# A change to a kernel

A Trainium2 kernel in raw Bass for eight cores. Each change is traced through the code before it is run; then its result is given, and at the end why.

## The inputs

From the reference program:

~~~python
kernel_name = 'mk_seq_postln_d1_jaxref_2048_ff2b0a'
def setup_inputs(seed: int = 0):
    np.random.seed(seed)
    _w = jnp.asarray
    def _L0_attn_setup():
        import jax, jax.numpy as jnp
        import numpy as np
        H = 16
        KVH = 4
        D = 128
        HID = 2048
        EPS = 1e-06
        GROUPS = H // KVH
        def elu_plus_one(x):
            return jax.nn.elu(x) + 1.0
        def _repeat_kv(x, b, s):
            x = x.reshape(b, s, KVH, 1, D)
            x = jnp.broadcast_to(x, (b, s, KVH, GROUPS, D))
            return x.reshape(b, s, H * D)
        def _split_heads(x, b, s, nh):
            return x.reshape(b, s, nh, D).transpose(0, 2, 1, 3)
        key = jax.random.key(seed)
        ks = jax.random.split(key, 8)
        s = 0.02
        return {'hidden_states': jax.random.normal(ks[0], (2, 4096, HID), jnp.float32), 'Wq': jax.random.normal(ks[1], (H * D, HID), jnp.float32) * s, 'bq': jnp.zeros((H * D,), jnp.float32), 'Wk': jax.random.normal(ks[2], (KVH * D, HID), jnp.float32) * s, 'bk': jnp.zeros((KVH * D,), jnp.float32), 'Wv': jax.random.normal(ks[3], (KVH * D, HID), jnp.float32) * s, 'bv': jnp.zeros((KVH * D,), jnp.float32), 'Wo': jax.random.normal(ks[4], (HID, H * D), jnp.float32) * s}
    _L0_attn_in = _L0_attn_setup()
    def _L0_ffn_setup():
        import jax, jax.numpy as jnp
        import numpy as np
        D_MODEL = 2048
        D_FF = 8192
        def absmean_quant(w):
            scale = jnp.mean(jnp.abs(w))
            mask = (jnp.abs(w) >= scale * 0.7).astype(w.dtype)
            return jnp.sign(w) * mask
        key = jax.random.key(seed)
        k_x, k_w1, k_w2 = jax.random.split(key, 3)
        x = jax.random.normal(k_x, (4, 4096, D_MODEL), dtype=jnp.float32)
        w1 = jax.random.normal(k_w1, (D_FF, D_MODEL), dtype=jnp.float32)
        b1 = jnp.zeros((D_FF,), dtype=jnp.float32)
        w2 = jax.random.normal(k_w2, (D_MODEL, D_FF), dtype=jnp.float32)
        b2 = jnp.zeros((D_MODEL,), dtype=jnp.float32)
        return {'x': x, 'w1': w1, 'b1': b1, 'w2': w2, 'b2': b2}
    _L0_ffn_in = _L0_ffn_setup()
    _d = {
        "L0_attn_hidden_states": _L0_attn_in["hidden_states"],
        "L0_attn_Wq": _L0_attn_in["Wq"],
        "L0_attn_bq": _L0_attn_in["bq"],
        "L0_attn_Wk": _L0_attn_in["Wk"],
        "L0_attn_bk": _L0_attn_in["bk"],
        "L0_attn_Wv": _L0_attn_in["Wv"],
        "L0_attn_bv": _L0_attn_in["bv"],
        "L0_attn_Wo": _L0_attn_in["Wo"],
        "L0_ffn_w1": _L0_ffn_in["w1"],
        "L0_ffn_b1": _L0_ffn_in["b1"],
        "L0_ffn_w2": _L0_ffn_in["w2"],
        "L0_ffn_b2": _L0_ffn_in["b2"],
    }
    _x0 = _d["L0_attn_hidden_states"]
    _d["L0_attn_hidden_states"] = jax.random.normal(jax.random.fold_in(jax.random.key(seed), 1), (4, 4096, 2048), dtype=_x0.dtype)
    del _x0
    return _d
~~~

## The kernel

This version passes the check below. Parts that the changes do not touch are left out, as marked.

~~~python
import contextlib
import numpy as np
import concourse.bass as bass
import concourse.mybir as mybir
from concourse.bass_utils import run_bass_kernel_spmd
F32 = mybir.dt.float32
BF16 = mybir.dt.bfloat16
FP8 = mybir.dt.float8e4
AF = mybir.ActivationFunctionType
ALU = mybir.AluOpType
EPS_ATTN = 1e-6
EPS_LN = 1e-5
# ... lines 13 to 16 left out
KB = 1024
NSC = 32
# ... lines 19 to 51 stand in the diff
ITEMS += [(c, g) for c in range(2, NCH) for g in range(4)]
# ... lines 53 to 64 stand in the diff
    es = contextlib.ExitStack()
    def din(name, shape):
        return nc.dram_tensor(name, shape, F32, kind="ExternalInput").ap()
# ... lines 68 to 73 left out
    w1h = din("w1h", [64, 128, 2048])
# ... lines 75 to 77 left out
    bv = din("bv", [128, 512])
    b1 = din("b1", [128, 64])
# ... lines 80 to 88 stand in the diff
    RW = nc.alloc_sbuf_tensor("RW", [128, 16384], BF16)
    MA = nc.alloc_sbuf_tensor("MA", [128, 4096], F32)
    MB = nc.alloc_sbuf_tensor("MB", [128, 4096], F32)
# ... lines 92 to 98 stand in the diff
    ident = nc.alloc_sbuf_tensor("ident", [128, 128], BF16).ap()
    kvsb = nc.alloc_sbuf_tensor("kvsb", [128, 512], BF16).ap()
# ... lines 101 to 103 left out
    b1_sb = nc.alloc_sbuf_tensor("b1_sb", [128, 64], F32).ap()
# ... lines 105 to 111 left out
    c_eps_ln = nc.alloc_sbuf_tensor("c_eps_ln", [128, 1], F32).ap()
    PBt = [nc.alloc_psum_tensor(f"PB{i}", [128, 512], F32) for i in range(8)]
    PB = [t.ap() for t in PBt]
# ... lines 115 to 119 left out
    def x_quarter(blk, q):
        base = r3 if blk < 4 else r1
# ... lines 122 to 127 left out
    def stage(j):
        return maf[:, j * 2048:(j + 1) * 2048] if j < 2 else mbf[:, 0:2048]
# ... lines 130 to 163 left out
    def wo_sb(ic, g):
        base, o = (rw, 0) if g < 2 else (r1, 0)
        o += ic * 1024 + (g % 2) * 512
        return base[:, o:o + 512]
    def wo_pair(half, pr):
        base, o = (rw, 0) if half == 0 else (r1, 0)
        return base[:, o + pr * 2048: o + (pr + 1) * 2048]
# ... lines 171 to 174 left out
    x1bf = mbb[:, 6144:8192]
    def w1q_sb(k):
        return mc8[:, (k % 4) * 2048:(k % 4 + 1) * 2048]
    def zt(i):
        return mcf[:, 2048 + (i % 2) * 512: 2048 + (i % 2 + 1) * 512]
    def w2q_sb(s, g, q):
# ... lines 181 to 200 stand in the diff
    def st_all(c):
        return stats[:, (c % 8) * 24:(c % 8 + 1) * 24]
    def sem(name):
        return es.enter_context(nc.semaphore(name))
    def sems(name, n):
        return [sem(f"{name}{i}") for i in range(n)]
    d_bq, d_b1, d_bk, d_bv, d_b2 = [sem(n) for n in ("d_bq", "d_b1", "d_bk", "d_bv", "d_b2")]
    d_wk, d_wv, d_x0 = sems("d_wk", 4), sems("d_wv", 4), sems("d_x0_", 4)
    d_x = sems("d_x", 8)
    d_st = sems("d_st", 3)
    d_h = sems("d_h", 3)
# ... lines 212 to 236 stand in the diff
    N_ST = [sum(w_slot(b) == j for b in range(NW_FULL)) for j in range(3)]
    def w_tile(i):
        return w1h[i] if i < 64 else w2h[(i - 64) // 16, (i - 64) % 16]
    def w_half(u):
        return w_tile(NW_FULL + u // 2)[:, (u % 2) * 1024:(u % 2 + 1) * 1024]
# ... lines 242 to 247 left out
    def sync_program(e):
        e.dma_start(out=bk1bc, in_=bk).then_inc(d_bk, 16)
        e.dma_start(out=bvbc, in_=bv).then_inc(d_bv, 16)
# ... lines 251 to 256 stand in the diff
            e.dma_start(out=stage(w_slot(i)), in_=w_tile(i)).then_inc(d_st[w_slot(i)], 16)
        for i in range(NW_ATT):
            load_w(i)
        e.wait_ge(t_q, 61)
        e.dma_start(out=yslot(0), in_=xres[0]).then_inc(d_yi[0], 16)
        e.dma_start(out=yslot(1), in_=xres[1]).then_inc(d_yi[1], 16)
        load_w(NW_ATT)
        load_w(NW_ATT + 1)
# ... lines 265 to 280 stand in the diff
            elif u == 2:
                e.wait_ge(t_tr, 2 * NCH)
# ... lines 283 to 301 stand in the diff
                e.wait_ge(a_abs, NW_ALL)
# ... lines 303 to 337 stand in the diff
        for q in range(4):
            e.dma_start(out=rw[:, q * 2048:(q + 1) * 2048], in_=wkh[q]).then_inc(d_wk[q], 16)
            e.dma_start(out=x_quarter(0, q), in_=xb[0, q]).then_inc(d_x0[q], 16)
        for q in range(4):
            e.dma_start(out=rw[:, 8192 + q * 2048: 8192 + (q + 1) * 2048],
                        in_=wvh[q]).then_inc(d_wv[q], 16)
        e.memset(ident, 1.0).then_inc(p_id)
        e.wait_ge(p_id, 1)
        e.affine_select(ident, ident, pattern=[[-1, 128]], compare_op=ALU.is_equal, fill=0.0,
                        base=0, channel_multiplier=1).then_inc(p_id)
# ... lines 348 to 361 left out
        for pr in range(8):
            if pr % 4 == 0:
                e.wait_ge(t_q, 55 + 3 * (pr // 4))
            e.dma_start(out=wo_pair(1, pr), in_=woh[1, pr]).then_inc(d_wo[1], 16)
        e.wait_ge(d_b2, 16)
        for c in range(NCH):
            e.wait_ge(v_xb, c + 1)
            e.tensor_tensor(yslot(c), yslot(c), b2bc, ALU.add).then_inc(p_b2)
            e.wait_ge(p_b2, c + 1)
            e.dma_start(out=x1s[c], in_=yslot(c)).then_inc(d_x1[c % 3], 16)
# ... lines 372 to 388 stand in the diff
                        in_=w2q_sb(0, g, q)).then_inc(d_w2s[g % 2], 16)
        def store_z(s, g, c):
            i = s * 32 + g * 8 + c
            e.wait_ge(v_z, i + 1)
# ... lines 393 to 428 left out
    def tensor_program(e):
        def kv_products(sc):
            e.wait_ge(v_sk, sc + 1)
            e.wait_ge(v_sv, sc + 1)
            for h in range(4):
                ins = e.matmul(PB[4 + h][:, 0:129], sk_sb(sc)[:, h * 128:(h + 1) * 128],
# ... lines 435 to 437 left out
        for sc in range(NSC):
            blk, cc = sc // 4, sc % 4
# ... lines 440 to 444 left out
            for dc in range(16):
# ... lines 446 to 448 left out
                ins = e.matmul(PB[sc % 2], xs(blk % 4, dc)[:, cc * 128:(cc + 1) * 128], wk_sb(dc),
# ... lines 450 to 455 left out
            for dc in range(16):
                if sc == 0 and dc % 4 == 0:
                    e.wait_ge(d_wv[dc // 4], 16)
                ins = e.matmul(PB[2 + sc % 2], xs(blk % 4, dc)[:, cc * 128:(cc + 1) * 128], wv_sb(dc),
# ... lines 460 to 476 left out
        for n, (ic, t) in enumerate(QORD):
# ... lines 478 to 481 left out
            for dc in range(16):
                ins = e.matmul(PB[n % 3], wq_sb(ic)[:, dc * 128:(dc + 1) * 128], x_own(t, dc),
# ... lines 484 to 487 left out
        def transposes(c):
            e.wait_ge(v_xb, c + 1)
            if c == 0:
                e.wait_ge(a_l, 64)
                e.wait_ge(p_id, 2)
            for half in range(2):
                if c >= 1:
                    e.wait_ge(a_x1T, 2 * c - 1 + half)
                for j in range(8):
                    dc = half * 8 + j
                    ins = e.transpose(PBb[5 + half][:, j * 128:(j + 1) * 128],
                                      x1bf[:, dc * 128:(dc + 1) * 128], ident)
                ins.then_inc(t_tr)
        def threshold(no, bank):
            e.wait_ge(v_thr, N_THR[no] + no + 2)
            e.matmul(PB[bank][:, 0:1], ones, thr[:, 6:7], start=True, stop=True).then_inc(t_thr)
        for i, (c, g) in enumerate(ITEMS):
# ... lines 505 to 509 left out
            else:
                e.wait_ge(v_y, i - 3)
            if i == 4:
                e.wait_ge(d_wo[1], 128)
            if g == 0 and c % 4 == 0:
                e.wait_ge(v_at, QORD.index((15, c // 4)) + 1)
            for ic in range(16):
                ins = e.matmul(PB[WO_BANK[i % 4]], attn_chunk(c, ic), wo_sb(ic, g),
                               start=(ic == 0), stop=(ic == 15))
            ins.then_inc(t_wo)
            if i < 2:
                qkv(62 + i)
# ... lines 522 to 564 stand in the diff
                    for q in range(16):
                        if P == 0:
                            if s == 0:
# ... lines 568 to 589 stand in the diff
            for q in range(16):
                if c == 0 and q % 4 == 0:
# ... lines 592 to 598 stand in the diff
    def vector_program(e):
        e.memset(c_none, -1.0).then_inc(v_init)
# ... lines 601 to 603 left out
        for sc in range(2):
            e.memset(sv_sb(sc), 1.0).then_inc(v_init)
        e.wait_ge(d_bk, 16)
        e.tensor_scalar(bk1bc, bk1bc, 1.0, None, ALU.add).then_inc(v_init)
        e.wait_ge(d_bq, 16)
        e.tensor_scalar(bq1_sb, bq_sb, 1.0, None, ALU.add).then_inc(v_init)
# ... lines 610 to 612 left out
        for sc in range(NSC):
# ... lines 614 to 646 left out
        def make_threshold(no):
            b = N_THR[no] + no
            if no == 0:
                e.wait_ge(a_abs, 64)
                res = wres[:, 0:64]
                e.tensor_scalar(res, wsum[:, 0:64], -K2048, None, ALU.add).then_inc(v_thr)
            else:
                nf = NW_FULL - 64
                res = wres
                e.wait_ge(a_abs, NW_ALL)
                e.tensor_scalar(res[:, 0:nf], wsum[:, 64:NW_FULL], -K2048, None, ALU.add).then_inc(v_thr)
                e.tensor_scalar(res[:, nf:], wsum[:, NW_FULL:], -K2048 / 2, None, ALU.add).then_inc(v_thr)
# ... lines 659 to 665 stand in the diff
            e.wait_ge(v_thr, b + 4)
            e.tensor_scalar(thr[:, 2 * no:2 * no + 1], thr[:, 2 * no + 1:2 * no + 2], -1.0, None,
                            ALU.mult).then_inc(v_thr)
            e.wait_ge(v_thr, b + 5)
        def ternary(dst, src, no, nb, signal):
            if nb >= 1:
                e.wait_ge(*last_tern[0])
            e.tensor_single_scalar(b8t, src, thr[:, 2 * no:2 * no + 1], ALU.is_le,
                                   saturate=False).then_inc(v_b)
            e.wait_ge(v_b, nb + 1)
            e.scalar_tensor_tensor(dst, src, thr[:, 2 * no + 1:2 * no + 2], b8t,
                                   ALU.is_ge, ALU.subtract, saturate=False).then_inc(signal)
# ... lines 678 to 686 stand in the diff
            r = g * 16 + q
            e.wait_ge(d_st[r % 3], w2_load_no(r))
            if g >= 1:
                if q == 0:
                    e.wait_ge(d_w2s[(g - 1) % 2], 256 * ((g - 1) // 2 + 1))
                if q < 15:
# ... lines 693 to 700 stand in the diff
            c, g = ITEMS[j]
            e.wait_ge(v_y, j + 1)
            e.bn_stats(st(c, g), yslot(c)[:, g * 512:(g + 1) * 512]).then_inc(v_bn)
            if j in ENDS:
                e.wait_ge(v_bn, j + 1)
                if c >= 2:
                    e.wait_ge(a_rs, c - 1)
                e.bn_aggr(mv[:, 2 * (c % 2):2 * (c % 2) + 2], st_all(c)).then_inc(v_ag)
        def finish_chunk(c):
            e.wait_ge(a_rs, c + 1)
            e.tensor_scalar(yslot(c), yslot(c), mv[:, 2 * (c % 2):2 * (c % 2) + 1],
                            rstd[:, c % 2:c % 2 + 1], ALU.subtract, ALU.mult).then_inc(v_x1)
# ... lines 713 to 718 left out
        for i, (c, g) in enumerate(ITEMS):
# ... lines 720 to 725 left out
            e.tensor_tensor(y, PB[WO_BANK[i % 4]], y, ALU.add).then_inc(v_y)
# ... lines 727 to 732 left out
            if i == THR1_ITEM - 1:
                make_threshold(0)
            if i in PRE_ITEM:
# ... lines 736 to 746 stand in the diff
            e.wait_ge(t_z, i + 1)
            e.wait_ge(d_zt[i % 2], 16 * (i // 2 + 1))
            e.tensor_tensor(zt(i), PB[F2_BANK[c // 4][c % 4]], zt(i), ALU.add).then_inc(v_z)
            e.wait_ge(v_z, i + 1)
# ... lines 751 to 756 stand in the diff
            tern_w2(0, q)
        for c in range(4):
            evict_z(0, 0, c)
        for g in range(4):
            if g < 3:
                for q in range(12):
                    tern_w2(g + 1, q)
            for c in range(4, 8):
                evict_z(0, g, c)
            if g < 3:
                for q in range(12, 16):
                    tern_w2(g + 1, q)
# ... lines 769 to 771 left out
        e.wait_ge(v_lt, 8)
        e.wait_ge(a_rs2, 1)
        for c in range(8):
# ... lines 775 to 781 stand in the diff
        for c in range(8):
            i = 56 + c
            e.wait_ge(t_z, i + 1)
            e.wait_ge(d_zb[c % 3], 32 * (c // 3 + 1))
            zg = zbuf(c % 3)[:, 1536:2048]
            e.tensor_tensor(zg, PB[F2_BANK[c // 4][c % 4]], zg, ALU.add).then_inc(v_z)
            e.wait_ge(v_z, i + 1)
            e.bn_stats(st(c, 3), zg).then_inc(v_bz)
            e.wait_ge(v_bz, i + 1)
            e.bn_aggr(mv[:, 2 * c:2 * c + 2], st_all(c)).then_inc(v_lt)
            e.wait_ge(v_lt, 8 + c + 1)
# ... lines 793 to 795 left out
    def scalar_program(e):
# ... lines 797 to 800 left out
        def abs_half(u):
            e.wait_ge(d_h[u % 3], 16 * (u // 3 + 1))
            i = NW_FULL + u
            e.activation(stage_half(u), stage_half(u), AF.Abs, accum_out=wsum[:, i:i + 1]).then_inc(a_abs)
        e.wait_ge(v_init, 6)
        for sc in range(NSC):
# ... lines 807 to 835 left out
        def chunk_rstd(c):
# ... lines 837 to 841 left out
            e.activation(lnv[:, c % 2:c % 2 + 1], mv[:, 2 * (c % 2) + 1:2 * (c % 2) + 2], AF.Ln,
                         bias=c_eps_ln).then_inc(a_ls)
# ... lines 844 to 860 left out
        def rstd_all():
            e.wait_ge(v_lt, 8)
            e.wait_ge(v_x1, NCH)
            e.activation(lnv, mv.rearrange("p (c two) -> p c two", two=2)[:, :, 1], AF.Ln,
                         bias=c_eps_ln).then_inc(a_ls2)
            e.wait_ge(a_ls2, 1)
            e.activation(rstd, lnv, AF.Exp, scale=-0.5).then_inc(a_rs2)
        def load_x1r(s, g, c):
            i = s * 32 + g * 8 + c
            if i == 0:
                for j in range(3):
                    e.wait_ge(d_x1[j], 16 * (6 if j == 0 else 5))
                e.wait_ge(v_thr, N_THR[2])
            if i >= 2:
# ... lines 875 to 907 stand in the diff
                            in_=x1s[8 + c, :, 1536:2048]).then_inc(d_zb[c % 3], 16)
        for c in range(8):
            e.wait_ge(v_lt, 8 + c + 1)
            e.wait_ge(v_ln, 8)
            e.activation(lnv[:, c:c + 1], mv[:, 2 * c + 1:2 * c + 2], AF.Ln, bias=c_eps_ln).then_inc(a_ls2)
            e.wait_ge(a_ls2, 2 + c)
            e.activation(rstd[:, c:c + 1], lnv[:, c:c + 1], AF.Exp, scale=-0.5).then_inc(a_rs2)
# ... lines 915 to 929 left out
def kernel(L0_attn_hidden_states, L0_attn_Wq, L0_attn_bq, L0_attn_Wk,
# ... lines 931 to 951 left out
    for c in range(8):
        b, half = c // 2, c % 2
# ... lines 954 to 966 left out
    for c in range(8):
        b, half = c // 2, c % 2
        outp[b, half * 2048:(half + 1) * 2048, :] = res.results[c]["out"]
    return outp
~~~

## The check

Each version is built for the chip and then run in the instruction-level simulator with its race detector on. The run must end, and the outputs must be finite and agree with the reference within bounds. A version can fail by a data race, a semaphore race, a deadlock, NaN or inf, wrong values, a read of memory that it has not written, or a refusal by the build. The simulator fills memory that was never written with NaN and refuses most reads of bytes that still belong to an earlier tile. The race detector takes semaphore waits and drains, with what follows from them, as order. Queue order serves between TensorE's matmuls and transposes, except in the row-tile case below; on another engine it does not order a compute instruction's write after an earlier compute instruction's read, whatever the distance. It also counts as data races, when nothing orders them, two engines on one PSUM bank and 32-partition quadrant, reads included; two matmuls from different row tiles of one tiling mode into one bank and quadrant; and two Pool instructions in which different Q7 cores both read or both write the same 16 partitions, the cores being counted from each operand's start partition. A wait on an engine's compute instruction covers its earlier compute instructions. Most reads of SBUF or PSUM bytes last written under another tensor's name are refused, padding included.

## Change 1, to the kernel above

~~~diff
--- before.py
+++ after.py
@@ -19,33 +19,30 @@
 NCH = 16
 NFC = 64
 W_KV0 = 6
-NW_KV = 32
-NW_Q = 40
-NW_WO = 24
+NW_KV = 22
+NW_Q = 32
+NW_WO = 14
 NW_ATT = NW_KV + NW_Q
 NW_FULL = NW_ATT + NW_WO
-NW_ALL = NW_FULL + 2 * (128 - NW_FULL)
-NW_HALF = NW_ALL - NW_FULL
+NW_HALF = 2 * (128 - NW_FULL)
+NW_ALL = NW_FULL + NW_HALF
 NW_COL2 = NW_ALL - 64
+NU = 64
+NU_CL = 4
+THR2_QUAD = 58
 def w_behind_kv(sc):
-    if sc < W_KV0:
-        return range(0)
-    a = sc - W_KV0 + max(0, sc - 26)
-    return range(a, a + (2 if sc >= 26 else 1))
+    a = sc - W_KV0
+    return range(a, a + 1) if 0 <= a < NW_KV else range(0)
 def w_behind_q(n):
-    a = NW_KV + n // 2 + (n + 1) // 8
-    return range(a, NW_KV + (n + 1) // 2 + (n + 2) // 8)
+    return range(NW_KV + n // 2, NW_KV + (n + 1) // 2)
 def w_behind_wo(i):
-    if i < 40:
-        return range(NW_ATT + (i + 1) // 2, NW_ATT + (i + 2) // 2)
-    a = NW_ATT + 20 + (i - 44) // 6
-    return range(a, a + 1) if i in (44, 50, 56, 62) else range(0)
-def w_behind_f(k):
-    return range(min(NW_HALF, 3 * k // 2), min(NW_HALF, 3 * (k + 1) // 2))
+    a = NW_ATT + i // 3
+    return range(a, a + 1) if i % 3 == 0 and i < 3 * NW_WO else range(0)
+def w_behind_u(u):
+    n = THR2_QUAD - 2
+    return range(NW_HALF * min(u, n) // n, NW_HALF * min(u + 1, n) // n)
 def w_slot(i):
-    if i < NW_ATT:
-        return i % 2
-    return (i - NW_ATT) % 3 if i < NW_ATT + 20 else 2
+    return i % 2 if i < NW_ATT else (i - NW_ATT) % 3
 QORD = [(ic, t) for ic in range(13) for t in range(4)]
 QORD += [(ic, t) for t in range(4) for ic in range(13, 16)]
 ITEMS = [(0, 0), (0, 1), (1, 0), (1, 1), (0, 2), (0, 3), (1, 2), (1, 3)]
@@ -53,12 +50,11 @@
 LAST = {c: ITEMS.index((c, 3)) for c in range(NCH)}
 ENDS = {i: c for c, i in LAST.items()}
 WO_BANK = [7, 1, 2, 0]
-F1_BANK = [(3, 4), (1, 2), (7, 0), (5, 6)]
-F2_BANK = [[3, 4, 1, 2], [7, 0, 5, 6]]
-THR1_ITEM = 10
+CL_BANK = [[3, 1, 2, 0], [4, 7, 5, 6], [0, 1, 2, 3], [4, 5, 6, 7]]
+F2_BANK = [[4, 5, 6, 7], [0, 1, 2, 3]]
+THR1_ITEM = 34
 W1_PRE = 4
 PRE_ITEM = [48, 52, 56, 60]
-THR2_STEP = 45
 W2_PRE = 3
 def build_nc():
     nc = bass.Bass("TRN2", target_bir_lowering=False)
@@ -80,9 +76,8 @@
     b2 = din("b2", [128, 2048])
     out = nc.dram_tensor("out", [2048, 2048], F32, kind="ExternalOutput").ap()
     x1s = nc.dram_tensor("x1s", [16, 128, 2048], F32, kind="Internal").ap()
-    x1td = nc.dram_tensor("x1td", [2, 128, 8192], BF16, kind="Internal").ap()
+    hd = nc.dram_tensor("hd", [2, 2, 128, 64 * 512], BF16, kind="Internal").ap()
     zs = nc.dram_tensor("zs", [16, 128, 2048], F32, kind="Internal").ap()
-    w1qd = nc.dram_tensor("w1qd", [64, 128, 2048], FP8, kind="Internal").ap()
     w2qd = nc.dram_tensor("w2qd", [4, 128, 64 * 512], FP8, kind="Internal").ap()
     R1 = nc.alloc_sbuf_tensor("R1", [128, 32768], BF16)
     R3 = nc.alloc_sbuf_tensor("R3", [128, 32768], BF16)
@@ -92,7 +87,7 @@
     MC = nc.alloc_sbuf_tensor("MC", [128, 3072], F32)
     r1, r1f = R1.ap(), R1.bitcast(F32).ap()
     r3, r3f, r38 = R3.ap(), R3.bitcast(F32).ap(), R3.bitcast(FP8).ap()
-    rw = RW.ap()
+    rw, rwf, rw8 = RW.ap(), RW.bitcast(F32).ap(), RW.bitcast(FP8).ap()
     maf, mab = MA.ap(), MA.bitcast(BF16).ap()
     mbf, mbb, mb8 = MB.ap(), MB.bitcast(BF16).ap(), MB.bitcast(FP8).ap()
     mcf, mcb, mc8 = MC.ap(), MC.bitcast(BF16).ap(), MC.bitcast(FP8).ap()
@@ -181,20 +176,40 @@
         if s == 0 and g == 0 and q < W2_PRE:
             return mb8[:, (10 + 2 * q) * KB:(12 + 2 * q) * KB]
         return r38[:, q * 2048:(q + 1) * 2048]
-    def hid(fc):
-        if fc < 16:
-            return rw[:, fc * 1024:(fc + 1) * 1024]
-        if fc < 48:
-            return r1[:, (fc - 16) * 1024:(fc - 15) * 1024]
-        return r3[:, 16384 + (fc - 48) * 1024: 16384 + (fc - 47) * 1024]
-    def x1T(s, t, dc):
-        if s == 0:
-            base, o = r3, t * 8192
-        else:
-            base, o = (mab if t == 0 else mbb), 0
-        return base[:, o + dc * 512: o + (dc + 1) * 512]
+    def w_half_block(fc, hf):
+        return w1q_sb(fc)[:, hf * 1024:(hf + 1) * 1024]
+    def w_sum(j, i):
+        o = (j % 2) * 5120 + i * 1024
+        return rw8[:, o:o + 1024]
+    def xblk(P, hf, th):
+        o = (2 * P + th) * 8192 + hf * 4096
+        return r3[:, o:o + 4096]
+    def xsum(P, i):
+        o = (P * 3 + i) * 4096
+        return r1[:, o:o + 4096]
+    def tq(u, i):
+        o = 2560 + ((u % 2) * 4 + i) * 512
+        return rwf[:, o:o + 512]
+    def hb(P, half, par):
+        base, o = (rw, 13312) if P == 0 else (r1, 30720)
+        o += half * 1024 + par * 512
+        return base[:, o:o + 512]
+    def hb_half(P, half):
+        base, o = (rw, 13312) if P == 0 else (r1, 30720)
+        return base[:, o + half * 1024: o + (half + 1) * 1024]
+    def hid(fc, half):
+        if half == 0:
+            o = (24576 + fc * 512) if fc < 12 else (fc - 12) * 512 if fc < 60 else 30720 + (fc - 60) * 512
+            return r1[:, o:o + 512]
+        if fc < 32:
+            return rw[:, fc * 512:(fc + 1) * 512]
+        return r3[:, 16384 + (fc - 32) * 512: 16384 + (fc - 31) * 512]
+    def hid_rows(a, b, half):
+        base, o = (r1, (24576 + a * 512) if a < 12 else (a - 12) * 512 if a < 60 else 30720) if half == 0 else (
+            (rw, a * 512) if a < 32 else (r3, 16384 + (a - 32) * 512))
+        return base[:, o:o + (b - a) * 512]
     def zre(c):
-        return r3f[:, (c % 3) * 2048:(c % 3 + 1) * 2048]
+        return stage(c % 3)
     zbuf = stage
     def st(c, g):
         return stats[:, (c % 8) * 24 + g * 6:(c % 8) * 24 + (g + 1) * 6]
@@ -212,25 +227,46 @@
     d_wq = sems("d_wq", 3)
     d_wo = sems("d_wo", 2)
     d_yi, d_y, d_x1 = sems("d_yi", 3), sems("d_y", 3), sems("d_x1_", 3)
-    d_w1s, d_w2s = sems("d_w1s", 4), sems("d_w2s", 2)
-    d_sp = sem("d_sp")
-    d_x1t = sems("d_x1t", 2)
+    d_w2s = sems("d_w2s", 2)
+    d_hs = sems("d_hs", 4)
+    d_ha, d_hb = sems("d_ha", 4), sems("d_hb", 4)
     d_zt, d_zs = sems("d_zt", 2), sems("d_zs", 2)
     d_zl, d_o1, d_zb, d_o2 = sems("d_zl", 3), sems("d_o1_", 3), sems("d_zb", 3), sems("d_o2_", 3)
-    d_w1l = sems("d_w1l", 4)
     d_w2l = sems("d_w2l", 4)
-    t_k, t_v, t_kv, t_q, t_n, t_qk, t_wo, t_tr, t_thr, t_h, t_w2, t_z = [
+    t_k, t_v, t_kv, t_q, t_n, t_qk, t_wo, t_tr, t_thr, t_cl, t_m, t_w2, t_z = [
         sem(n) for n in ("t_k", "t_v", "t_kv", "t_q", "t_n", "t_qk", "t_wo", "t_tr", "t_thr",
-                         "t_h", "t_w2", "t_z")]
+                         "t_cl", "t_m", "t_w2", "t_z")]
     (v_init, v_kb, v_sk, v_sv, v_kvev, v_m, v_sq, v_at, v_y, v_bn, v_ag, v_x1, v_xb, v_thr,
-     v_b, v_w1, v_w2, v_z, v_bz, v_ln, v_lt) = [
+     v_b, v_w1, v_w2, v_z, v_bz, v_ln, v_lt, v_bs, v_q) = [
         sem(n) for n in ("v_init", "v_kb", "v_sk", "v_sv", "v_kvev", "v_m", "v_sq", "v_at", "v_y",
                          "v_bn", "v_ag", "v_x1", "v_xb", "v_thr", "v_b", "v_w1", "v_w2", "v_z",
-                         "v_bz", "v_ln", "v_lt")]
-    a_e, a_abs, a_eq, a_l, a_r, a_x1T, a_ls, a_rs, a_h, a_ls2, a_rs2 = [
+                         "v_bz", "v_ln", "v_lt", "v_bs", "v_q")]
+    a_e, a_abs, a_eq, a_l, a_r, a_x1T, a_ls, a_rs, a_h, a_c, a_ls2, a_rs2 = [
         sem(n) for n in ("a_e", "a_abs", "a_eq", "a_l", "a_r", "a_x1T", "a_ls", "a_rs", "a_h",
-                         "a_ls2", "a_rs2")]
-    p_id, p_b2 = sem("p_id"), sem("p_b2")
+                         "a_c", "a_ls2", "a_rs2")]
+    p_id, p_b2, p_bs, p_q, p_c = [sem(n) for n in ("p_id", "p_b2", "p_bs", "p_q", "p_c")]
+    M1, M4, M5, M6, M7, M2, M3 = range(1, 8)
+    def n_m(u, i):
+        return 7 * (u - NU_CL) + i
+    C1, C4, C5 = 1, 2, 3
+    def n_c(u, i):
+        return 3 * (u - NU_CL) + i
+    VD, VG, VH, VF, VC21, VC12 = range(1, 7)
+    def n_q(u, i):
+        return 6 * (u - NU_CL) + i
+    HF, H21, H12, H22 = range(1, 5)
+    def n_h(u, i):
+        return 4 * u + i
+    def n_hs(j):
+        return 16 * (j + 1)
+    Q5, Q1, Q6, Q7, Q2 = range(1, 6)
+    def n_qs(j, i):
+        return 5 * (j - NU_CL // 2) + i
+    def n_pc(u):
+        return 2 * (u - NU_CL) + 2
+    def m_bank(u, i):
+        return (n_m(u, i) - 1) % 8
+    THR2_BANK = m_bank(THR2_QUAD, M7)
     N_THR = [0, 5, 11]
     N_W = [16 * (1 + sum(w_slot(b) == w_slot(i) for b in range(i))) for i in range(NW_FULL)]
     W_PREV = [max([b for b in range(i) if w_slot(b) == w_slot(i)], default=-1) for i in range(NW_FULL)]
@@ -251,6 +287,10 @@
         e.dma_start(out=bq_sb, in_=bq).then_inc(d_bq, 16)
         e.dma_start(out=b1_sb, in_=b1).then_inc(d_b1, 16)
         e.wait_ge(t_k, W_KV0 - 1)
+        def load_hid(P, half, a, b, signal):
+            e.wait_ge(d_hs[2 * P + half], n_hs((b - 1) // 2))
+            e.dma_start(out=hid_rows(a, b, half),
+                        in_=hd[P, half, :, a * 512:b * 512]).then_inc(signal, 16)
         def load_w(i):
             if W_PREV[i] >= 0:
                 e.wait_ge(a_abs, W_PREV[i] + 1)
@@ -265,16 +305,14 @@
         e.wait_ge(t_q, 64)
         e.dma_start(out=yslot(2), in_=xres[2]).then_inc(d_yi[2], 16)
         e.dma_start(out=b2bc, in_=b2).then_inc(d_b2, 16)
-        for i in range(NW_ATT + 2, NW_ATT + 21):
+        for i in range(NW_ATT + 2, NW_FULL):
             load_w(i)
-        for k in range(W1_PRE):
-            if k < 2:
-                e.wait_ge(a_abs, NW_ATT + 19 + k)
+        def load_w1(k):
+            if k >= 2:
+                e.wait_ge(v_w1, k - 1)
             else:
-                e.wait_ge(v_w1, k - 1)
+                e.wait_ge(a_abs, NW_FULL - 1 + k)
             e.dma_start(out=stage(k % 2), in_=w1h[k]).then_inc(d_st[k % 2], 16)
-            if k >= 1:
-                load_w(NW_ATT + 20 + k)
         def load_half(u):
             if u < 2:
                 e.wait_ge(a_abs, NW_FULL)
@@ -283,19 +321,20 @@
             else:
                 e.wait_ge(a_abs, NW_FULL + u - 2)
             e.dma_start(out=stage_half(u), in_=w_half(u)).then_inc(d_h[u % 3], 16)
-        for k in range(W1_PRE, NFC):
-            e.wait_ge(v_w1, k - 1)
-            e.dma_start(out=stage(k % 2), in_=w1h[k]).then_inc(d_st[k % 2], 16)
-            if k == W1_PRE:
-                load_half(0)
-                load_half(1)
-            if k == W1_PRE + 1:
-                load_half(2)
-            if k >= 6:
-                for u in w_behind_f(k - 6):
-                    if u + 3 < NW_HALF:
-                        load_half(u + 3)
-        for r in range(64):
+        for k in range(5):
+            load_w1(k)
+        for h in range(3):
+            load_half(h)
+        for u in range(NU):
+            if 5 + u < NFC and u >= 1:
+                load_w1(4 + u)
+            for h in w_behind_u(u - 1) if u >= 1 else ():
+                if h + 3 < NW_HALF:
+                    load_half(h + 3)
+            if u == 32:
+                load_hid(0, 0, 0, 12, d_ha[0])
+        load_w1(NFC - 1)
+        def load_w2(r):
             if r < 2:
                 e.wait_ge(v_w1, 63 + r)
             elif r == 2:
@@ -303,35 +342,47 @@
             else:
                 e.wait_ge(v_w2, r - 2)
             e.dma_start(out=stage(r % 3), in_=w2h[r // 16, r % 16]).then_inc(d_st[r % 3], 16)
-        for j in range(4):
-            e.wait_ge(d_w1s[j], 16 * 16)
-        e.wait_ge(t_h, 128)
-        for k in range(4):
-            e.dma_start(out=w1q_sb(k), in_=w1qd[k]).then_inc(d_w1l[k % 4], 16)
-        e.wait_ge(v_w2, 64)
-        e.wait_ge(d_sp, 32)
-        e.dma_start(out=mab, in_=x1td[0]).then_inc(d_x1t[0], 16)
-        e.wait_ge(t_z, 4)
-        e.dma_start(out=mbb, in_=x1td[1]).then_inc(d_x1t[1], 16)
-        for k in range(4, NFC):
-            e.wait_ge(t_h, 128 + 2 * (k - 3))
-            e.dma_start(out=w1q_sb(k), in_=w1qd[k]).then_inc(d_w1l[k % 4], 16)
-            if k == 40:
-                e.wait_ge(d_w2s[0], 16 * 32)
-                e.wait_ge(d_w2s[1], 16 * 32)
-                for j in range(3):
-                    e.wait_ge(d_o1[j], 16 * (3 if j < 2 else 2))
-                for u in range(4):
-                    e.dma_start(out=r38[:, u * 8192:(u + 1) * 8192],
-                                in_=w2qd[0, :, u * 8192:(u + 1) * 8192]).then_inc(d_w2l[u], 16)
+        for r in range(3):
+            load_w2(r)
+        e.wait_ge(t_m, n_m(62, M3))
+        load_hid(0, 0, 12, 36, d_ha[1])
+        load_w2(3)
+        e.wait_ge(t_m, n_m(63, M3))
+        load_hid(0, 0, 36, 60, d_ha[2])
+        load_w2(4)
+        e.wait_ge(d_hs[2], n_hs(31))
+        e.wait_ge(d_hs[3], n_hs(31))
+        load_hid(0, 0, 60, 64, d_ha[3])
+        e.wait_ge(v_q, n_q(63, VC12))
+        e.wait_ge(p_c, n_pc(63))
+        e.wait_ge(a_h, n_h(63, H22))
+        e.wait_ge(d_hs[1], n_hs(31))
+        for i in range(4):
+            load_w2(5 + i)
+            load_hid(0, 1, 16 * i, 16 * i + 16, d_hb[i])
+        for r in range(9, 64):
+            load_w2(r)
+        e.wait_ge(t_z, 28)
+        load_hid(1, 0, 0, 12, d_ha[0])
+        load_hid(1, 0, 12, 36, d_ha[1])
+        load_hid(1, 0, 36, 60, d_ha[2])
+        load_hid(1, 0, 60, 64, d_ha[3])
+        def reload_w2(g, qt):
+            if qt < 3:
+                e.wait_ge(t_w2, 15 * (3 + g) + 4 * (qt + 1))
+            else:
+                e.wait_ge(t_z, 8 * (4 + g))
+            e.dma_start(out=r38[:, qt * 8192:(qt + 1) * 8192],
+                        in_=w2qd[g, :, qt * 8192:(qt + 1) * 8192]).then_inc(d_w2l[qt], 16)
+        e.wait_ge(d_w2s[0], 16 * 32)
+        e.wait_ge(d_w2s[1], 16 * 32)
+        for qt in range(4):
+            reload_w2(0, qt)
+        for i in range(4):
+            load_hid(1, 1, 16 * i, 16 * i + 16, d_hb[i])
         for g in range(1, 4):
-            for u in range(4):
-                if u < 3:
-                    e.wait_ge(t_w2, 45 + 15 * (g - 1) + 4 * (u + 1))
-                else:
-                    e.wait_ge(t_z, 32 + 8 * g)
-                e.dma_start(out=r38[:, u * 8192:(u + 1) * 8192],
-                            in_=w2qd[g, :, u * 8192:(u + 1) * 8192]).then_inc(d_w2l[u], 16)
+            for qt in range(4):
+                reload_w2(g, qt)
         for j in range(3):
             e.wait_ge(d_o2[j], 16 * (3 if j < 2 else 2))
     def gpsimd_program(e):
@@ -372,17 +423,41 @@
             if c + 3 < NCH:
                 e.wait_ge(d_x1[c % 3], 16 * (c // 3 + 1))
                 e.dma_start(out=yslot(c + 3), in_=xres[c + 3]).then_inc(d_y[c % 3], 16)
-            if c == 13:
-                for k in range(W1_PRE):
-                    e.wait_ge(v_w1, k + 1)
-                    e.dma_start(out=w1qd[k], in_=w1q_sb(k)).then_inc(d_w1s[k % 4], 16)
-                e.wait_ge(a_x1T, 24)
-                e.dma_start(out=x1td[0], in_=r3[:, 16384:24576]).then_inc(d_sp, 16)
+            if c == 14:
+                e.wait_ge(t_wo, 64)
+                e.tensor_tensor(xsum(0, 1), xblk(0, 0, 0), xblk(0, 0, 1), ALU.add).then_inc(p_bs)
         e.wait_ge(a_x1T, 32)
-        e.dma_start(out=x1td[1], in_=r3[:, 24576:32768]).then_inc(d_sp, 16)
-        for k in range(W1_PRE, NFC):
-            e.wait_ge(v_w1, k + 1)
-            e.dma_start(out=w1qd[k], in_=w1q_sb(k)).then_inc(d_w1s[k % 4], 16)
+        e.wait_ge(d_x1[0], 16 * 6)
+        e.tensor_tensor(xsum(1, 1), xblk(1, 0, 0), xblk(1, 0, 1), ALU.add).then_inc(p_bs)
+        def sum_block(j, i):
+            a11, a12 = w_half_block(2 * j, 0), w_half_block(2 * j, 1)
+            a21, a22 = w_half_block(2 * j + 1, 0), w_half_block(2 * j + 1, 1)
+            if i == Q5:
+                e.wait_ge(v_w1, 2 * j + 1)
+                if j >= 4:
+                    e.wait_ge(t_m, n_m(2 * (j - 2) + 1, M3))
+                e.tensor_tensor(w_sum(j, 0), a11, a12, ALU.add, saturate=False).then_inc(p_q)
+            else:
+                if i == Q1:
+                    e.wait_ge(v_w1, 2 * j + 2)
+                x, y, op, k = {Q1: (a11, a22, ALU.add, 1), Q6: (a21, a11, ALU.subtract, 2),
+                               Q7: (a12, a22, ALU.subtract, 3), Q2: (a21, a22, ALU.add, 4)}[i]
+                e.tensor_tensor(w_sum(j, k), x, y, op, saturate=False).then_inc(p_q)
+        def last_sums(u):
+            e.wait_ge(v_q, n_q(u, VC12))
+            e.tensor_tensor(tq(u, 3), tq(u, 3), tq(u, 2), ALU.add).then_inc(p_c)
+            e.wait_ge(p_c, n_pc(u) - 1)
+            e.tensor_tensor(tq(u, 3), tq(u, 3), tq(u, 1), ALU.subtract).then_inc(p_c)
+        for i in (Q5, Q1, Q6, Q7, Q2):
+            sum_block(2, i)
+        for u in range(NU_CL, NU):
+            j, P = u // 2, u % 2
+            if u > NU_CL:
+                last_sums(u - 1)
+            if j + 1 < 32:
+                for i in (Q5,) if P == 0 else (Q1, Q6, Q7, Q2):
+                    sum_block(j + 1, i)
+        last_sums(NU - 1)
         def store_w2(g, q):
             e.wait_ge(v_w2, g * 16 + q + 1)
             e.dma_start(out=w2qd[g, :, q * 2048:(q + 1) * 2048],
@@ -522,43 +597,82 @@
             if i - 4 in ENDS:
                 transposes(ENDS[i - 4])
             if i == THR1_ITEM:
-                e.wait_ge(v_at, 64)
                 threshold(0, 4)
+        for u in range(NU_CL):
+            j, P = u // 2, u % 2
+            e.wait_ge(v_w1, 2 * j + 2)
+            for o, (th, par) in enumerate(((0, 0), (0, 1), (1, 0), (1, 1))):
+                if u == 0:
+                    e.wait_ge(v_y, (60, 62, 63, 64)[o])
+                    e.wait_ge(a_x1T, 16)
+                if u == 1:
+                    if o == 0:
+                        e.wait_ge(v_thr, N_THR[1])
+                        e.wait_ge(a_x1T, 24)
+                    if o == 2:
+                        e.wait_ge(a_x1T, 32)
+                if u >= 2:
+                    e.wait_ge(a_h, 4 * (u - 2) + 4)
+                for dc in range(16):
+                    ins = e.matmul(PB[CL_BANK[u][o]], w1q_sb(2 * j + par)[:, dc * 128:(dc + 1) * 128],
+                                   xblk(P, dc // 8, th)[:, (dc % 8) * 512:(dc % 8 + 1) * 512],
+                                   start=(dc == 0), stop=(dc == 15))
+                ins.then_inc(t_cl)
+                if u == 0 and o == 2:
+                    transposes(15)
+        def product(u, i, w, x):
+            for dc in range(8):
+                ins = e.matmul(PB[m_bank(u, i)], w[:, dc * 128:(dc + 1) * 128], x[:, dc * 512:(dc + 1) * 512],
+                               start=(dc == 0), stop=(dc == 7))
+            ins.then_inc(t_m)
+        for u in range(NU_CL, NU):
+            j, P = u // 2, u % 2
+            first = u == NU_CL
+            if u == THR2_QUAD:
+                e.wait_ge(v_q, n_q(u - 1, VH))
+                threshold(1, THR2_BANK)
+            if P == 0:
+                e.wait_ge(p_q, n_qs(j, Q1))
+            if u < NU_CL + 2:
+                e.wait_ge(v_bs, 2 * P + 2)
+            if first:
+                e.wait_ge(a_h, 12)
+            elif u >= NU_CL + 2:
+                e.wait_ge(v_q, n_q(u - 2, VC12))
+            product(u, M1, w_sum(j, 1), xsum(P, 0))
+            if u < NU_CL + 2:
+                e.wait_ge(v_bs, 4 + 2 * P + 2)
+            if not first:
+                e.wait_ge(a_c, n_c(u - 1, C1))
+            product(u, M4, w_half_block(2 * j + 1, 1), xblk(P, 1, 0))
+            if not first:
+                e.wait_ge(a_c, n_c(u - 1, C4))
+            product(u, M5, w_sum(j, 0), xblk(P, 1, 1))
+            if P == 0:
+                e.wait_ge(p_q, n_qs(j, Q6))
+            if u < NU_CL + 2:
+                e.wait_ge(p_bs, P + 1)
+            if not first:
+                e.wait_ge(a_c, n_c(u - 1, C5))
+            product(u, M6, w_sum(j, 2), xsum(P, 1))
+            if P == 0:
+                e.wait_ge(p_q, n_qs(j, Q7))
+            if u == THR2_QUAD:
+                e.wait_ge(v_thr, N_THR[2])
+            if first:
+                e.wait_ge(a_h, 16)
+            else:
+                e.wait_ge(v_q, n_q(u - 1, VH))
+            product(u, M7, w_sum(j, 3), xsum(P, 2))
+            if P == 0:
+                e.wait_ge(p_q, n_qs(j, Q2))
+            if not first:
+                e.wait_ge(v_q, n_q(u - 1, VF))
+            product(u, M2, w_sum(j, 4), xblk(P, 0, 0))
+            if not first:
+                e.wait_ge(v_q, n_q(u - 1, VC21))
+            product(u, M3, w_half_block(2 * j, 0), xblk(P, 0, 1))
         for s in range(2):
-            for k in range(NFC):
-                if s == 0:
-                    if k == 1:
-                        e.wait_ge(v_y, 64)
-                    if k >= 4:
-                        e.wait_ge(a_h, 2 * (k - 4) + 2)
-                    if k == 0:
-                        e.wait_ge(v_thr, N_THR[1])
-                        e.wait_ge(a_x1T, 16)
-                    if k == 2:
-                        transposes(15)
-                    if k == 3:
-                        e.wait_ge(a_x1T, 32)
-                    if k == THR2_STEP:
-                        e.wait_ge(a_h, 2 * (THR2_STEP - 2) + 2)
-                        threshold(1, F1_BANK[(THR2_STEP - 2) % 4][0])
-                    if k == THR2_STEP + 2:
-                        e.wait_ge(v_thr, N_THR[2])
-                    e.wait_ge(v_w1, k + 1)
-                else:
-                    if k == 0:
-                        e.wait_ge(v_z, 28)
-                        e.wait_ge(d_x1t[0], 16)
-                        e.wait_ge(d_x1t[1], 16)
-                    if k == 2:
-                        e.wait_ge(v_z, 32)
-                    if k >= 4:
-                        e.wait_ge(a_h, 128 + 2 * (k - 4) + 2)
-                    e.wait_ge(d_w1l[k % 4], 16 * (k // 4 + 1))
-                for t in range(2):
-                    for dc in range(16):
-                        ins = e.matmul(PB[F1_BANK[k % 4][t]], w1q_sb(k)[:, dc * 128:(dc + 1) * 128],
-                                       x1T(s, t, dc), start=(dc == 0), stop=(dc == 15))
-                    ins.then_inc(t_h)
             for g in range(4 if s == 0 else 3):
                 for P in range(2):
                     p = s * 8 + 2 * g + P
@@ -568,22 +682,27 @@
                                 e.wait_ge(v_w2, g * 16 + q + 1)
                             elif q % 4 == 0:
                                 e.wait_ge(d_w2l[q // 4], 16 * (g + 1))
-                        if g == 0 and q == 0:
-                            e.wait_ge(a_h, s * 128 + (124 if P == 0 else 128))
-                        if g == 0 and P == 0 and q == 15:
-                            e.wait_ge(a_h, s * 128 + 128)
+                        if g == 0 and P == 0 and q in (0, 3, 9, 15):
+                            e.wait_ge(d_ha[(0, 3, 9, 15).index(q)], 16 * (s + 1))
+                        if g == 0 and P == 1 and q % 4 == 0:
+                            e.wait_ge(d_hb[q // 4], 16 * (s + 1))
                         for j in range(4):
                             fc = 4 * q + j
                             for cc in range(4):
-                                if q == 0 and j == 0 and g >= 1:
-                                    e.wait_ge(v_z, 4 * (p - 2) + cc + 1)
-                                c = P * 4 + cc
-                                ins = e.matmul(PB[F2_BANK[P][cc]], hid(fc)[:, c * 128:(c + 1) * 128],
+                                if fc == 0:
+                                    if p >= 2:
+                                        e.wait_ge(v_z, 4 * (p - 2) + cc + 1)
+                                    elif p == 0:
+                                        e.wait_ge(v_q, n_q(62, VC12))
+                                        e.wait_ge(a_c, n_c(63, C5))
+                                    elif cc == 0:
+                                        e.wait_ge(v_q, n_q(63, VC12))
+                                ins = e.matmul(PB[F2_BANK[P][cc]], hid(fc, P)[:, cc * 128:(cc + 1) * 128],
                                                w2q_sb(s, g, q)[:, j * 512:(j + 1) * 512],
                                                start=(fc == 0), stop=(fc == 63))
                                 if fc == 63:
                                     ins.then_inc(t_z)
-                        if P == 1 and q < 15 and g < 3:
+                        if P == 1 and q < 15:
                             ins.then_inc(t_w2)
         for c in range(8):
             e.wait_ge(v_z, 48 + c + 1)
@@ -592,7 +711,8 @@
                     e.wait_ge(d_w2l[q // 4], 16 * 4)
                 for j in range(4):
                     fc = 4 * q + j
-                    ins = e.matmul(PB[F2_BANK[c // 4][c % 4]], hid(fc)[:, c * 128:(c + 1) * 128],
+                    ins = e.matmul(PB[F2_BANK[c // 4][c % 4]],
+                                   hid(fc, c // 4)[:, (c % 4) * 128:(c % 4 + 1) * 128],
                                    w2q_sb(1, 3, q)[:, j * 512:(j + 1) * 512],
                                    start=(fc == 0), stop=(fc == 63))
             ins.then_inc(t_z)
@@ -659,7 +779,7 @@
             e.wait_ge(v_thr, b + 1)
             e.reduce_sum(thr[:, 6:7], res, mybir.AxisListType.X).then_inc(v_thr)
             e.wait_ge(t_thr, no + 1)
-            bank = 4 if no == 0 else F1_BANK[(THR2_STEP - 2) % 4][0]
+            bank = 4 if no == 0 else THR2_BANK
             e.tensor_scalar(thr[:, 4:5], PB[bank][:, 0:1], C24, CBAR, ALU.mult, ALU.add).then_inc(v_thr)
             e.wait_ge(v_thr, b + 3)
             e.tensor_scalar(thr[:, 2 * no + 1:2 * no + 2], thr[:, 4:5], C07, None, ALU.mult).then_inc(v_thr)
@@ -678,9 +798,10 @@
         last_tern = [None]
         def tern_w1(k):
             e.wait_ge(d_st[k % 2], w1_load_no(k))
-            if k >= 4:
-                e.wait_ge(t_h, 2 * (k - 4) + 2)
-                e.wait_ge(d_w1s[k % 4], 16 * (k // 4))
+            if 4 <= k < 8:
+                e.wait_ge(t_cl, 8 * (k // 2 - 1))
+            elif k >= 8:
+                e.wait_ge(t_m, n_m(2 * (k // 2 - 2) + 1, M3))
             ternary(w1q_sb(k), stage(k % 2), 0, k, v_w1)
             last_tern[0] = (v_w1, k + 1)
         def tern_w2(g, q):
@@ -693,8 +814,10 @@
                     e.wait_ge(t_w2, 15 * (g - 1) + q + 1)
                 else:
                     e.wait_ge(t_z, 8 * g)
+            elif q == 0:
+                e.wait_ge(a_abs, NW_ALL)
             elif q == W2_PRE:
-                e.wait_ge(t_h, 128)
+                e.wait_ge(t_m, n_m(62, M3))
             ternary(w2q_sb(0, g, q), stage(r % 3), 1, 64 + r, v_w2)
             last_tern[0] = (v_w2, r + 1)
         def bn_item(j):
@@ -736,11 +859,50 @@
                 tern_w1(PRE_ITEM.index(i))
         bn_item(63)
         finish_chunk(15)
-        for k in range(W1_PRE, NFC):
-            tern_w1(k)
-            if k - W1_PRE == THR2_STEP - 1:
+        e.wait_ge(a_x1T, 16)
+        e.tensor_tensor(xsum(0, 0), xblk(0, 0, 0), xblk(0, 1, 1), ALU.add).then_inc(v_bs)
+        e.tensor_tensor(xsum(0, 2), xblk(0, 1, 0), xblk(0, 1, 1), ALU.add).then_inc(v_bs)
+        e.wait_ge(a_x1T, 32)
+        e.tensor_tensor(xsum(1, 0), xblk(1, 0, 0), xblk(1, 1, 1), ALU.add).then_inc(v_bs)
+        e.wait_ge(d_x1[1], 16 * 5)
+        e.tensor_tensor(xsum(1, 2), xblk(1, 1, 0), xblk(1, 1, 1), ALU.add).then_inc(v_bs)
+        tern_w1(4)
+        tern_w1(5)
+        e.wait_ge(v_bs, 4)
+        for P in range(2):
+            e.wait_ge(t_cl, 12 + 4 * P)
+            e.wait_ge(p_bs, P + 1)
+            e.tensor_tensor(xblk(P, 0, 1), xblk(P, 0, 1), xblk(P, 1, 1), ALU.subtract).then_inc(v_bs)
+            e.tensor_tensor(xblk(P, 1, 0), xblk(P, 1, 0), xblk(P, 0, 0), ALU.subtract).then_inc(v_bs)
+        def sum_c12(u):
+            e.wait_ge(t_m, n_m(u, M3))
+            e.tensor_tensor(tq(u, 2), PB[m_bank(u, M3)], tq(u, 2), ALU.add).then_inc(v_q)
+        for u in range(NU_CL, NU):
+            j, P = u // 2, u % 2
+            if u > NU_CL:
+                sum_c12(u - 1)
+            if u == THR2_QUAD:
                 make_threshold(1)
-        for q in range(W2_PRE):
+            if j + 1 < 32:
+                tern_w1(2 * (j + 1) + P)
+            elif u == NU - 1:
+                tern_w2(0, 0)
+            e.wait_ge(a_c, n_c(u, C5))
+            if u >= NU_CL + 2:
+                e.wait_ge(a_h, n_h(u - 2, H22))
+            e.tensor_tensor(tq(u, 3), tq(u, 1), tq(u, 2), ALU.subtract).then_inc(v_q)
+            e.wait_ge(v_q, n_q(u, VD))
+            e.tensor_tensor(tq(u, 0), tq(u, 0), tq(u, 3), ALU.add).then_inc(v_q)
+            e.wait_ge(t_m, n_m(u, M6))
+            e.wait_ge(v_q, n_q(u, VG))
+            e.tensor_tensor(tq(u, 3), PB[m_bank(u, M6)], tq(u, 0), ALU.add).then_inc(v_q)
+            e.wait_ge(t_m, n_m(u, M7))
+            e.wait_ge(v_q, n_q(u, VH))
+            e.tensor_tensor(tq(u, 0), PB[m_bank(u, M7)], tq(u, 0), ALU.add).then_inc(v_q)
+            e.wait_ge(t_m, n_m(u, M2))
+            e.tensor_tensor(tq(u, 1), PB[m_bank(u, M2)], tq(u, 1), ALU.add).then_inc(v_q)
+        sum_c12(NU - 1)
+        for q in range(1, W2_PRE):
             tern_w2(0, q)
         def evict_z(s, g, c):
             i = s * 32 + g * 8 + c
@@ -751,6 +913,7 @@
             e.bn_stats(st(c, g), zt(i)).then_inc(v_bz)
         def aggregate(s):
             e.wait_ge(v_bz, 32 * (s + 1))
+            e.wait_ge(a_rs, NCH)
             for c in range(8):
                 e.bn_aggr(mv[:, 2 * c:2 * c + 2], st_all(c)).then_inc(v_lt)
         for q in range(W2_PRE, 16):
@@ -775,7 +938,6 @@
             e.wait_ge(d_zl[c % 3], 16 * (c // 3 + 1))
             e.tensor_scalar(zre(c), zre(c), mv[:, 2 * c:2 * c + 1], rstd[:, c:c + 1],
                             ALU.subtract, ALU.mult).then_inc(v_ln)
-        e.wait_ge(v_ln, 8)
         for g in range(3):
             for c in range(8):
                 evict_z(1, g, c)
@@ -875,33 +1037,79 @@
                 e.wait_ge(d_zs[i % 2], n_zst(i - 2))
                 e.wait_ge(v_bz, i - 1)
             e.dma_start(out=zt(i), in_=x1s[s * 8 + c, :, g * 512:(g + 1) * 512]).then_inc(d_zt[i % 2], 16)
+        def store_hid(u, half):
+            j, P = u // 2, u % 2
+            e.wait_ge(a_h, n_h(u, H21 if half == 0 else H22))
+            e.dma_start(out=hd[P, half, :, 2 * j * 512:(2 * j + 2) * 512],
+                        in_=hb_half(P, half)).then_inc(d_hs[2 * P + half], 16)
+        def gelu(u, half, par, src):
+            j, P = u // 2, u % 2
+            if j == 0 and P == 1:
+                e.wait_ge(p_b2, NCH)
+            if j >= 1 and par == 0:
+                e.wait_ge(d_hs[2 * P + half], n_hs(j - 1))
+            e.activation(hb(P, half, par), src, AF.Gelu,
+                         bias=b1_sb[:, 2 * j + par:2 * j + par + 1]).then_inc(a_h)
         e.wait_ge(d_b1, 16)
-        for s in range(2):
-            for k in range(NFC):
-                for t in range(2):
-                    e.wait_ge(t_h, s * 128 + 2 * k + t + 1)
-                    if s == 0 and k == 16 and t == 0:
-                        for j in range(3):
-                            e.wait_ge(d_x1[j], 16 * (6 if j == 0 else 5))
-                    if s == 0 and k == 48 and t == 0:
-                        e.wait_ge(d_sp, 32)
-                    e.activation(hid(k)[:, t * 512:(t + 1) * 512], PB[F1_BANK[k % 4][t]], AF.Gelu,
-                                 bias=b1_sb[:, k:k + 1]).then_inc(a_h)
-                if s == 0 and k == 2:
+        for u in range(NU_CL):
+            for o, (th, par) in enumerate(((0, 0), (0, 1), (1, 0), (1, 1))):
+                e.wait_ge(t_cl, 4 * u + o + 1)
+                gelu(u, th, par, PB[CL_BANK[u][o]])
+                if o % 2 == 1:
+                    store_hid(u, th)
+                if u == 0 and o == 2:
                     evict_x1T(15)
-                if s == 0:
-                    for u in w_behind_f(k):
-                        abs_half(u)
-                if s == 1 and k == 3:
-                    rstd_all()
-            for g in range(4 if s == 0 else 3):
-                for c in range(8):
-                    load_x1r(s, g, c)
+            for h in w_behind_u(u):
+                abs_half(h)
+        def copy_product(u, i, k, slot):
+            e.wait_ge(t_m, n_m(u, i))
+            if u >= NU_CL + 2 and k != C1:
+                e.wait_ge(p_c, n_pc(u - 2))
+            if u >= NU_CL + 2:
+                e.wait_ge(a_h, n_h(u - 2, H22))
+            e.activation(tq(u, slot), PB[m_bank(u, i)], AF.Copy).then_inc(a_c)
+        for u in range(NU_CL, NU):
+            halves = list(w_behind_u(u))
+            if u > NU_CL:
+                e.wait_ge(v_q, n_q(u - 1, VC12))
+                gelu(u - 1, 1, 0, tq(u - 1, 2))
+            copy_product(u, M1, C1, 0)
+            if u > NU_CL:
+                store_hid(u - 1, 0)
+            for h in halves[:1]:
+                abs_half(h)
+            copy_product(u, M4, C4, 1)
+            copy_product(u, M5, C5, 2)
+            if u > NU_CL:
+                e.wait_ge(p_c, n_pc(u - 1))
+                gelu(u - 1, 1, 1, tq(u - 1, 3))
+            for h in halves[1:]:
+                abs_half(h)
+            if u > NU_CL:
+                store_hid(u - 1, 1)
+            e.wait_ge(v_q, n_q(u, VF))
+            gelu(u, 0, 0, tq(u, 0))
+            e.wait_ge(v_q, n_q(u, VC21))
+            gelu(u, 0, 1, tq(u, 1))
+        store_hid(NU - 1, 0)
+        e.wait_ge(v_q, n_q(NU - 1, VC12))
+        gelu(NU - 1, 1, 0, tq(NU - 1, 2))
+        e.wait_ge(p_c, n_pc(NU - 1))
+        gelu(NU - 1, 1, 1, tq(NU - 1, 3))
+        store_hid(NU - 1, 1)
+        for g in range(4):
+            for c in range(8):
+                load_x1r(0, g, c)
+        rstd_all()
+        for g in range(3):
+            for c in range(8):
+                load_x1r(1, g, c)
         for c in range(8):
             if c == 0:
-                e.wait_ge(t_h, 256)
                 e.wait_ge(d_zs[0], 16 * 28)
                 e.wait_ge(d_zs[1], 16 * 28)
+                for j in range(3):
+                    e.wait_ge(d_o1[j], 16 * (3 if j < 2 else 2))
             if c < 3:
                 e.dma_start(out=zbuf(c % 3)[:, 0:1536], in_=zs[8 + c, :, 0:1536]).then_inc(d_zb[c % 3], 16)
                 e.dma_start(out=zbuf(c % 3)[:, 1536:2048],
~~~

### Trace

1. Hunks in order.
- Constants: NW_KV=22, NW_Q=32, NW_WO=14, so NW_ATT=54, NW_FULL=68, NW_HALF=120, NW_ALL=188. THR1_ITEM=34. New CL_BANK and F2_BANK.
- DRAM: `x1td` and `w1qd` go, `hd` comes.
- Views: `rwf`, `rw8`, `w_sum`, `xblk`, `xsum`, `tq`, `hb`, `hid`, `hid_rows`. `zre` becomes `stage`.
- Semaphores: `d_hs`, `d_ha`, `d_hb`, `t_cl`, `t_m`, `v_bs`, `v_q`, `a_c`, `p_bs`, `p_q`, `p_c`; `t_h`, `d_sp`, `d_x1t`, `d_w1s`, `d_w1l` go.
- Sync: new w1/half schedule, `load_hid`, w2 reloads.
- GpSimd: `xsum(P,1)`, weight sums, `last_sums`; spills gone.
- Tensor: 4 classical units, 60 seven-product units, second GEMM from reloaded hidden rows.
- Vector: block sums, recombination, new ternary waits.
- Scalar: product copies, Gelu into `hb`, stores to `hd`. The `k == 16` wait on all `d_x1` goes.

2. Algebra. With a11=block(2j,0), a12, a21, a22 and b11=xblk(P,0,0), b12=th 1, b21=hf 1, b22: M1=(a11+a22)(b11+b22), M4=a22(b21-b11), M5=(a11+a12)b22, M6=(a21-a11)(b11+b12), M7=(a12-a22)(b21+b22), M2=(a21+a22)b11, M3=a11(b12-b22). VF gives M1+M4-M5+M7=C11. VC21 gives M2+M4=C21, VC12 gives M3+M5=C12. `last_sums` gives (M1+M4-M5+M6)+(M3+M5)-(M2+M4)=M1-M2+M3+M6=C22. All four agree. Weight sums lie in -2..2, small integers that FP8 holds exactly. The added bf16 rounding of x sums is of ordinary size.

3. RW bytes. `w_sum` takes 0..10240. `tq` starts at 2560*4=10240 and ends at 26624. `hb(0)` starts at 13312*2=26624 and ends at 30720, under 32768. Disjoint. Both `w_sum` parities are separate, and Q5 of block j waits for M3 of unit 2(j-2)+1, which closes reuse from j=4 on; j=3 is the first block in its half of `w_sum`.

4. Product banks. Unit 4: M1..M3 in banks 0,1,2,3,4,5,6. Unit 5: M1 bank 7, M4 bank 0 after C1(4), M5 bank 1 after C4(4), M6 bank 2 after C5(4), M7 bank 3 after VH(4), M2 bank 4 after VF(4), M3 bank 5 after VC21(4). Unit 6: M1 bank 6 after VC12(4). Entry: unit 2 occupies banks 0-3 and `a_h` 12 frees them; unit 3 occupies 4-7 and `a_h` 16 comes before M7 in bank 4. At u=58, M7's bank is (7*54+4)%8=6. The last user there is M6(57), freed by VH(57), waited before `threshold`. M7(58) then waits `N_THR[2]`. No bank is shared unordered.

5. `tq` hazards on Vector. VG waits VD, VH waits VG, VF waits VH; VC21 writes slot 1 after VD was waited; C12 writes slot 2, likewise. Reuse at u+2: the copies wait `p_c` and `H22`, and C1 to slot 0 waits `a_h` H22(u-2), later than HF. VD rewriting slot 3 waits H22(u-2). Each instruction has at most one PSUM input.

6. Does `threshold(0, 4)` at item 34 lose protection with `v_at, 64` gone? `threshold` waits `v_thr` 2, raised by Vector after item 33, when the `v_at` instructions of the attention phase are behind it. That wait covers earlier Vector reads. Sums: items 0,3,..,27 bring indices 54..63, so `a_abs` 64 is reachable before item 33.

7. Does `e.wait_ge(t_wo, 64)` inside GpSimd c=14 deadlock? Chunk 15's Wo needs `yslot(15)`, loaded at c=12, and its bias add follows `v_xb`. Nothing in the remaining Wo items needs GpSimd's c=15. No cycle. At u=58 Vector waits `a_abs` 188; the halves end at u=55. No cycle either.

8. R1 now. `xsum(P,i)` covers elements 0..24576. `hid_rows(0,12,0)` covers 24576..30720; `hb(1)` covers 30720..32768. What lay in R1 before? `wo_pair(1, ...)` takes 0..16384. `yslot` is left out, but its loads show its place: yslots 0 and 1 load after `t_q` 61 (own-token group 2 finished), `yslot(2)` and `b2bc` after `t_q` 64 (group 3 finished). The new waits fit: `xsum(1,1)` at 16384..20480 waits `d_x1[0]` 96, and `xsum(1,2)` at 20480..24576 waits `d_x1[1]` 80. So yslots 0 and 1 fill 16384..24576, while `yslot(2)` and `b2bc`, 4096 bf16 elements each, fill 24576..32768. Whichever comes first, 24576..30720 touches `yslot(2)`.

9. `hb(1)`: `if j == 0 and P == 1: e.wait_ge(p_b2, NCH)` orders Scalar after every read of `b2bc`. That suits `b2bc` at 28672..32768 and puts `yslot(2)` at 24576..28672, wholly inside `hid_rows(0,12,0)`.

10. Who reads `yslot(2)` last? GpSimd at c=14: `e.dma_start(out=x1s[c], in_=yslot(c)).then_inc(d_x1[c % 3], 16)`, the fifth increment of `d_x1[2]`, reaching 80. Waits on `d_x1[2]`: `if c + 3 < NCH` at c=2,5,8,11 gives 16..64. c=14 skips it. GpSimd afterwards waits only `d_x1[0]`, Vector only `d_x1[1]`. Scalar's old loop over three at k=16 is deleted; the surviving one is in `load_x1r` at i=0, after unit 63.

11. The writer: Sync at u=32 runs `load_hid(0, 0, 0, 12, d_ha[0])`. Its wait is `d_hs[0]` >= 16*(5+1)=96, the stores of pairs 0..5 for P=0. These follow Gelus, products and `p_c`. Could `p_c` imply the c=14 store? It shows that GpSimd issued that DMA and later ran instructions, not that the DMA finished. Sync's waits by then, `t_k`, `t_q`, `t_tr`, `v_w1`, `a_abs` and `d_hs`, carry only what steps 8-10 list. The Trainium skill's DMA page says that completion is not FIFO per issuing engine and that only the full semaphore count shows completion. So the DMA read of `yslot(14)` and the DMA write of hidden rows 0..7 are unordered, however far apart in time.

12. Is this closed by an omitted line? Omitted Vector, Scalar and Tensor lines could hold a `d_x1[2]` wait of 80, but no printed consumer before `load_x1r` needs chunk 14's store, and that the old code waited on all three just before filling R1 suggests none exists.

13. Remaining places. `hid_rows(12,36)` goes to 0..12288, `xsum(0,*)`, after M3(62). `hid_rows(36,60)` goes to 12288..24576 after M3(63). `hid_rows(60,64)` overwrites `hb(1)` after `d_hs[2]`, `d_hs[3]`. Half 1 fills RW after `v_q`, `p_c`, `a_h` and `d_hs[1]`, with `d_hs[0]` waited in `load_hid`. Pass 1 reloads wait `t_z` 28, then 32 by `reload_w2(0,3)`; rows for half 0 are read by the c<4 products, which end at 28. These hold.

14. Weighing: values, banks and progress come out consistent. The fault is the lost wait on `d_x1[2]` = 80 before `load_hid(0,0,0,12)`. The data would be right in simulated time, but nothing orders the two accesses. The forecast is a data race in R1 between the x1s[14] store and the hidden reload; what remains uncertain is the omitted lines.

Verdict before the run: it fails with a data race (chance of passing: 20 in 100).

### Result

The version passed the check. It also gave the right result on a Trainium2 chip.

## Why change 1 passed

A near version failed with a data race:

~~~text
RaceCondition: Single-core race (core 0)
WRITE(MA) without proper synchronization with prior op WRITE(MA) that updates d_st0 to 512, but this WRITE only waited on d_st0 >= 496. Both are SDMA packets (numbered per (queue, engine) ring, over the whole run, in the order their producers registered them): prior is packets on HWDGE queue of SP (qSPDynamicHW) engines 0,1,2,3,4,5,6,7,8,9,10,11,12,13,14,15 (#74 on engine 0); current is packets on HWDGE queue of SP (qSPDynamicHW) engines 0,1,2,3,4,5,6,7,8,9,10,11,12,13,14,15 (#76 on engine 0): same ring (engine 0), but no packet from #74 up to (not including) #76 carries DMB or WB, and a bit o [cut]
[cut]
~~~

From that version to this one:

~~~diff
--- before.py
+++ after.py
@@ -209,5 +209,6 @@
             (rw, a * 512) if a < 32 else (r3, 16384 + (a - 32) * 512))
         return base[:, o:o + (b - a) * 512]
-    zre = stage
+    def zre(c):
+        return stage(c % 3)
     zbuf = stage
     def st(c, g):
@@ -311,5 +312,5 @@
                 e.wait_ge(v_w1, k - 1)
             else:
-                e.wait_ge(a_abs, NW_FULL - 2 + k if NW_WO % 3 == 2 else NW_FULL)
+                e.wait_ge(a_abs, NW_FULL - 1 + k)
             e.dma_start(out=stage(k % 2), in_=w1h[k]).then_inc(d_st[k % 2], 16)
         def load_half(u):
~~~

The riskiest place is the hand-over of `stage(0)` and `stage(1)` from the abs pass to the w1 loads. With `NW_FULL` = 68 and `NW_ATT` = 54, the last full tiles are 66 (slot (66-54)%3 = 0) and 67 (slot 1). `load_w1(0)` overwrites slot 0, so it needs the abs of tile 66, `a_abs` 67; `load_w1(1)` needs 68. The line `e.wait_ge(a_abs, NW_FULL - 1 + k)` gives exactly 67 and 68.

The near version took `NW_FULL - 2 + k` because 14 % 3 == 2, giving 66 and 67, one abs too few each. The message matches. Slot 0 receives 27 attention tiles (the even ones below 54) and five more (54, 57, 60, 63, 66): 32 loads, 512 on `d_st0`. `a_abs` 66 proves only the load of tile 63, the 31st: 496. So w1 block 0's DMA and tile 66's DMA both wrote MA unordered. The rule, from the skill page on DMA, is that only a completion semaphore orders a DMA's write after an earlier DMA's write, even on one queue; the message applies the same.

The kernel before rotated over three slots only for the first 20 tiles after `NW_ATT` and kept the rest in slot 2; this change carries the rotation to the last full tile, so the count had to be redone.

The trace in hindsight. Step 11 went wrong. It asked whether `p_c` shows chunk 14's store complete and answered from "completion is not FIFO". Step 10 had named the Pool wait on `d_x1[0]`, but step 11 made no use of that line, `e.wait_ge(d_x1[0], 16 * 6)`, which is chunk 15's full count. The skill page says each engine's increment is a strongly ordered write landing after every earlier write of that SDMA engine, and SWDGE posts on all 16; the non-FIFO caution concerns DMAs on fewer engines. Chunks 14 and 15 are same-shaped stores from one queue, so 96 on `d_x1[0]` likely covers chunk 14. That order then passes through `p_bs` to `product(u, M6, ...)`, the Gelus, `d_hs[0]` and `load_hid(0, 0, 0, 12, d_ha[0])`. No message names this pair, so its treatment by the detector is inferred from the pass. Step 12 then read the old code's three-way wait as evidence that no order exists, and step 14 repeated that nothing orders the two accesses.

No step visited `e.wait_ge(a_abs, NW_FULL - 1 + k)`, where the near version broke. Counting slots of tiles 66 and 67 closes it.

To carry over. When a change alters how many tiles rotate through staging slots, recompute for each first load of the next phase which tile last used its slot and the exact semaphore value its reader leaves. Before calling a DMA store unordered, check whether a later same-shaped store from the same queue, on all 16 engines, was awaited in full.
